# A change to a kernel

A Trainium2 kernel in raw Bass for eight cores. Each change is traced through the code before it is run; then its result is given, and at the end why.

## The inputs

From the reference program:

~~~python
kernel_name = 'mk_hybrid_d1_jaxref_r8_827d92'
~~~

The reference program's inputs, by name, type and shape, before any split over the cores:

~~~text
L0_attn_a_x: float32 [2, 1024, 128]
L0_attn_a_Wq: float32 [128, 128]
L0_attn_a_bq: float32 [128]
L0_attn_a_Wkd: float32 [128, 64]
L0_attn_a_bkd: float32 [64]
L0_attn_a_Wku: float32 [32, 256]
L0_attn_a_bku: float32 [256]
L0_attn_a_Wo: float32 [128, 128]
L0_attn_a_bo: float32 [128]
L0_attn_b_W_q: float32 [128, 128]
L0_attn_b_W_k: float32 [128, 128]
L0_attn_b_W_v: float32 [128, 128]
L0_attn_b_W_o: float32 [128, 128]
L0_attn_b_W_down_kv: float32 [128, 32]
L0_attn_b_W_up_k: float32 [32, 128]
L0_attn_b_W_up_v: float32 [32, 128]
L0_ffn_gate_w: float32 [64, 128]
L0_ffn_gate_bias: float32 [64]
L0_ffn_eg_w: float32 [64, 64, 128]
L0_ffn_eu_w: float32 [64, 64, 128]
L0_ffn_ed_w: float32 [64, 128, 64]
L0_ffn_sg_w: float32 [128, 128]
L0_ffn_su_w: float32 [128, 128]
L0_ffn_sd_w: float32 [128, 128]
~~~

## The kernel

This version passes the check below. Parts that the changes do not touch are left out, as marked.

~~~python
from contextlib import ExitStack
import concourse.bass as bass
from concourse import mybir
F32 = mybir.dt.float32
BF16 = mybir.dt.bfloat16
F16 = mybir.dt.float16
ALU = mybir.AluOpType
ACT = mybir.ActivationFunctionType
AX = mybir.AxisListType
U32 = mybir.dt.uint32
P = 128
B, T, C, H = 2, 1024, 128, 16
D = C // H
CORES = 8
KT = T // P
OWN = B * KT // CORES
PAIRS_OF_TILES = KT // OWN
HG = 4
NG = H // HG
BANK = 512
E, I, TOPK, GROUPS, TOPG = 64, 64, 6, 8, 4
PAIRS = E // 2
LAT = 32
EPS = 1e-5
XS, WS, HS = 16.0, 256.0, 16.0
QS = 16.0
# ... lines 27 to 31 left out
ROWS1, PITCH1 = TERMS * D, 32
# ... lines 33 to 39 left out
    def __init__(self, nc, whole, scope, label, like=None):
        self.nc, self.whole, self.scope, self.label = nc, whole, scope, label
        self.sems, self.like = {}, like.sems if like else {}
    def sem(self, *names):
        for n in names:
            if n not in self.sems:
                self.sems[n] = self.like[n] if n in self.like else \
                    self.whole.enter_context(self.nc.semaphore(f"{n}_{self.label}"))
        made = [self.sems[n] for n in names]
        return made if len(made) > 1 else made[0]
    def sb(self, name, shape, dt):
        return self.scope.enter_context(self.nc.sbuf_tensor(f"{name}_{self.label}", shape, dt))
def clear_semaphores(sp, phases):
    numbers = sorted({s.num for ph in phases for s in ph.sems.values()})
    first = numbers[0]
    for n, after in zip(numbers, numbers[1:] + [None]):
# ... lines 56 to 58 left out
def kernel_program(nc, ins, spread, out):
    with ExitStack() as whole:
        def keep(s, shape, dt):
            return whole.enter_context(nc.sbuf_tensor(s, shape, dt))
        ps = whole.enter_context(nc.psum_tensor("ps", [P, 8 * BANK], F32))
        def bank(i, n=1):
            return ps[:, i * BANK:(i + n) * BANK]
        phases = {}
        def phase(label, scope, like=None):
            phases[label] = Phase(nc, whole, scope, label, phases.get(like))
            return phases[label]
        row = lambda a: a.rearrange("(o n) -> o n", o=1)
        first = {"ident": (ins["ident"], [P, P], F32), "factors": (ins["factors"], [P, 16], F32),
                 "wq": (ins["wq"], [P, NG, P], F32), "qk_bias": (ins["qk_bias"], [P, 4 * NG], F32),
                 "wkd": (ins["wkd"], [P, 2, LROWS], F32), "bkd": (ins["bkd"], [LROWS, 2], F32),
                 "wku": (ins["wku"], [LROWS, NG * P + C], F32),
                 "bv": (row(ins["bv"]).broadcast_to([P, C]), [P, C], F32)}
        later = {"ident_h": (ins["ident_h"], [P, P], F16),
                 "causal": (ins["causal"], [P, BANK], F32),
                 "wo": (ins["wo"], [P, C], F32), "bo": (row(ins["bo"]).broadcast_to([P, C]), [P, C], F32),
                 "gate": (ins["gate_w"], [P, E], F32),
                 "gate_bias": (row(ins["gate_bias"]).broadcast_to([P, E]), [P, E], F32),
                 "pick": (ins["pick"], [P, PICKED, P], F16)}
# ... lines 82 to 87 left out
        x_tok = keep("x_tok", [P, KT, C], F32)
        v_group = keep("v_group", [P, KT, NG, HG, 32], F32)
        wh = keep("wh", [P, PAIRS + 1, 3 * P], F16)
        wl = keep("wl", [P, PAIRS + 1, 3 * P], F16)
        first_loaded, later_loaded, second_loaded = (
            whole.enter_context(nc.semaphore(s)) for s in ("first_loaded", "later_loaded", "second_loaded"))
        attn_first = keep("attn_tok", [P, KT, NG, HG, D], F32)
        with ExitStack() as layer:
            def lb(s, shape, dt):
                return layer.enter_context(nc.sbuf_tensor(s, shape, dt))
            q_stack = lb("q_stack", [P, NG, HG, T], F16)
            k_stack = lb("k_stack", [P, NG, T], F16)
            with ExitStack() as scope:
                x_first = scope.enter_context(nc.sbuf_tensor("x_first", [P, KT, C], F32))
                xnT = scope.enter_context(nc.sbuf_tensor("xnT_1", [P, T], F32))
                q_flat = scope.enter_context(nc.sbuf_tensor("q_flat", [P, NG, T], F16))
                with ExitStack() as norm:
                    norm_phase(nc, phase("norm1", norm), x_first, KT, w, xnT, bank,
                               start=(ins["x"], ins["x_own_order"], x_tok, v_group, first_loaded,
                                      [(w[k], first[k][0]) for k in first], later_loaded,
# ... lines 108 to 116 stand in the diff
            score = layer.enter_context(nc.sbuf_tensor("score", [P, KT, E], F32))
            with ExitStack() as scope:
                xnT = scope.enter_context(nc.sbuf_tensor("xnT_2", [P, T], F32))
                norm_phase(nc, phase("norm2", scope), x_tok, KT, w, xnT, bank, halves=(xh, xl, score),
                           attention=(attn_first, w["wo"]))
            with ExitStack() as scope:
                moe_phase(nc, phase("moe1", scope), w, x_tok, KT, xh, xl, score, wh, wl, bank,
                          loads=(second_loaded, [(w[k], second[k][0]) for k in second]),
                          over=[phases[n] for n in ("norm1", "project1", "attention1")])
        with ExitStack() as layer:
            def lb(s, shape, dt):
                return layer.enter_context(nc.sbuf_tensor(s, shape, dt))
            q_stack = lb("q_stack2", [P, STACKS2, PER2, OWN * P], F16)
            k_stack = lb("k_stack2", [P, STACKS2, KPOS2 * P], F16)
            attn_tok = lb("attn_tok2", [P, OWN, NG, HG, D], F32)
            keys = DecayedKeys(nc, w, lb("wu3", [LROWS, 2, WU2], F16), lb("sides3", [LROWS, 2, KPOS2 * P], F16), k_stack)
            with ExitStack() as scope:
                xnT = attn_first[:, :, :, :, :].rearrange("p t g h d -> p (t g h d)")
                q_flat = scope.enter_context(nc.sbuf_tensor("q_flat2", [P, STACKS2, OWN * P], F16))
# ... lines 136 to 150 left out
def norm_phase(nc, ph, x, tiles, w, xnT, bank, halves=None, attention=None, start=None):
    per = min(4, tiles)
    width = per * P
    chunks = tiles // per
    ident = w["ident"]
# ... lines 156 to 175 left out
    def columns(t):
        return slice(t % per * P, (t % per + 1) * P)
# ... lines 178 to 181 left out
            def _(sp):
                x_tiles = x_in.rearrange("(t p) c -> p t c", p=P)
                for k in range(chunks):
                    sp.dma_start(x[:, part(k), :], x_tiles[:, part(k), :]).then_inc(x_loaded[k], 16)
                for dst, src in first:
                    sp.dma_start(dst.ap(), src).then_inc(first_loaded, 16)
                for dst, src in later:
                    sp.dma_start(dst.ap(), src).then_inc(later_loaded, 16)
                sp.dma_start(x_tok[:, :, :], x_own_order.rearrange("(t p) c -> p t c", p=P)).then_inc(later_loaded, 16)
# ... lines 191 to 230 left out
        def _(pool):
            if start:
                nc.gpsimd.memset(v_group[:, :, :, :, D:D + 1], 1.0)
                nc.gpsimd.memset(v_group[:, :, :, :, D + 1:], 0.0)
            pool.wait_ge(preset, 1)
            for k in range(chunks):
                pool.wait_ge(var_ready, k + 1)
                nc.gpsimd.tensor_tensor(ve[:, 2, part(k)], ve[:, 0, part(k)], ve[:, 1, part(k)], ALU.pow)\
                    .then_inc(rstd_ready, 1)
# ... lines 240 to 296 left out
MQ1, MK1, MQ2, MK2, CK2, MSIDE, MLAT, MLATW, SEL, UNSEL = 0, 1, 2, 3, 4, 5, 6, 7, 8, 8 + PAIRS_OF_TILES
# ... lines 298 to 316 left out
    jobs = [(o, g, k) for o in range(2) for g in range(NG) for k in range(chunks)]
    factors, stacks = w["factors"], (q_flat, k_stack)
# ... lines 319 to 322 left out
        def _(pool):
            clear(nc, q_stack).then_inc(cleared, 1)
        @block.sync
        def _(sp):
            sp.wait_ge(cleared, 1)
            for g in range(NG):
                sp.wait_ge(stacked, (g + 1) * chunks)
                for h in range(HG):
                    rows = slice(PITCH1 * h, PITCH1 * (h + 1))
                    sp.dma_start(q_stack[rows, g, h, :], q_flat[rows, g, :]).then_inc(placed, 16)
            sp.wait_ge(placed, 16 * NG * HG)
# ... lines 334 to 410 left out
def project_second(nc, ph, w, xnT, v_group, q_flat, q_stack, keys, bank):
# ... lines 412 to 414 left out
    wu, sides3, k_stack, pieces = keys.wu, keys.sides3, keys.k_stack, keys.pieces
    kv = ph.sb("kv", [P, T], F32)
    raw = ph.sb("lat_raw", [LROWS, T], F32)
# ... lines 418 to 425 left out
    RING, TAKEN = 6, 3
    taken = ph.sb("k_high_of_low_rows", [P, TAKEN, BANK], F16)
# ... lines 428 to 434 left out
    jobs = keys.jobs(0)
    factors = w["factors"]
# ... lines 437 to 444 left out
    with nc.Block() as block:
        @block.sync
        def _(sp):
            sp.wait_ge(cleared, 1)
            sp.wait_ge(q_stacked, STACKS2)
            for h in range(PER2):
                rows = slice(PITCH2 * h, PITCH2 * (h + 1))
                sp.dma_start(q_stack[rows, :, h, :], q_flat[rows, :, :]).then_inc(placed, 16)
            sp.wait_ge(placed, 16 * PER2)
# ... lines 454 to 535 left out
            def split(c):
                dve.wait_ge(side_taken[c], 1)
                nc.vector.tensor_tensor(sides3[:, :, piece(c)], sides[:, :, piece(c)], side_high[:, :, piece(c)],
                                        ALU.subtract).then_inc(side_split[c], 1)
# ... lines 540 to 565 left out
        def _(pool):
# ... lines 567 to 574 left out
            nc.gpsimd.tensor_tensor(plain3[:, :], raw[:, :], plain_high[:, :], ALU.subtract).then_inc(plain_split, 1)
            for s in range(2 * chunks, STACKS2):
                query(s)
class DecayedKeys:
    TAKEN = 3
    def __init__(self, nc, w, wu, sides3, k_stack):
        self.nc, self.w, self.wu, self.sides3, self.k_stack = nc, w, wu, sides3, k_stack
        self.pieces = [(k * BANK, BANK) for k in range(T // BANK)] + [(T, OWN * P)]
    def jobs(self, g):
        stacks = HG // PER2
        return [(g * stacks + s, c) for c in range(len(self.pieces)) for s in range(stacks)]
    def piece(self, c):
        return slice(self.pieces[c][0], self.pieces[c][0] + self.pieces[c][1])
    def product(self, dst, s, c):
        for side in range(2):
            last = self.nc.tensor.matmul(dst, self.wu[:, side, s * P:(s + 1) * P], self.sides3[:, side, self.piece(c)],
                                         start=side == 0, stop=side == 1)
        return last
# ... lines 593 to 630 stand in the diff
    def __init__(self, w, q_stack, k_stack):
        self.q_stack, self.k_stack = q_stack, k_stack
    def q(self, g, h):
        stack, h = divmod(g * HG + h, PER2)
        return self.q_stack[:, stack, h, :]
    def k(self, g, h):
        return self.k_stack[:, (g * HG + h) // PER2, :]
    def max_row(self, g, h):
        stack, h = divmod(g * HG + h, PER2)
        row = PITCH2 * h + ROWS2
        return self.q_stack[row:row + 1, stack, h, :]
    def units(self):
        units = []
        for h in range(HG):
            for i in range(OWN):
                cut, end = (i + 1) * P, OWN * P
                pieces = [(h, i, 0, cut, 0)]
                if cut < end:
                    pieces.append((h, i, T + cut, T + end, cut))
                pieces.append((h, i, end, BANK, end))
                units.append((pieces, (h, [2 * i], BANK, ("diagonal", ALU.mult, 3 * P - i * P))))
                units.append(([(h, i, BANK, T, 0)], (h, [2 * i + 1], T - BANK, None)))
        return units
    def banks(self):
        own = OWN * P
        before = [(0, 0, 0, own, 0, 0, False), (1, 1, P, own, 0, 0, False)]
        after = [(KT, 0, 0, P, P, P, True), (KT + 1, 1, 0, own, own, own + P, True)]
        whole = [(j, j, 0, own) for j in range(OWN, KT)]
        def at(j, col):
# ... lines 660 to 666 stand in the diff
    Q = QT * P
    NU, NS = len(units), len(steps)
    O_BANKS = -(-Q // BANK)
    o_width = min(Q, BANK)
    o_tiles = o_width // P
    MR = HG * QT
    S_BANKS = scores.s_banks
    ST_BANKS = 8 - S_BANKS - O_BANKS
    O_BANK = 8 - O_BANKS
    PROBS = scores.lag + 2
    prob = ph.sb("prob", [P, PROBS, HG, BANK], F32)
    o_sum = ph.sb("o_sum", [P, Q], F32)
    half_max = ph.sb("half_max", [P, HG, QT, 2], F32)
# ... lines 680 to 708 stand in the diff
    last_of_half = {}
    for a, segs in enumerate(steps):
        for n, seg in enumerate(segs):
            last_of_half[seg[2] // BANK] = (a, n)
    cost = {"ST": 1, "PV": 4, "ON": 1}
    AHEAD = scores.ahead
    EARLY = scores.early
    LAG = scores.lag
    def main_of(g):
        items = []
        for s in range(NS if g < NG else LAG):
            behind = (g, s - LAG) if s >= LAG else (g - 1, s - LAG + NS)
            pv = [("PV", *behind, 0)] if behind[0] >= 0 else []
            st = [("ST", g, s, h) for h in range(HG)] if g < NG else []
            items += st[:2] + pv + st[2:]
            if g and s == LAG:
                items += [("ON", g - 1, o, 0) for o in range(O_BANKS)]
        return items
# ... lines 727 to 733 stand in the diff
    main = [item for g in range(NG) for item in main_of(g)]
    span = sum(cost[m[0]] for m in main) * (NG - 1 - EARLY) / NG
    passed, turn, turned = 0, None, 0
    for item in main:
        upto = min(len(todo), int(AHEAD + (len(todo) - AHEAD) * (passed + cost[item[0]] / 2) / span))
# ... lines 739 to 742 left out
        done = max(done, upto)
# ... lines 744 to 750 left out
    slots = [item for item in order if item[0] in ("S", "K", "MT", "ON")]
    number = {item: n for n, item in enumerate(slots)}
# ... lines 753 to 755 left out
    for item in order:
# ... lines 757 to 760 left out
    def slot_bank(n):
        return bank(n % (S_BANKS + ST_BANKS) if n < NU else n % S_BANKS)
    def slots_before(n):
        return n - (S_BANKS + ST_BANKS) + 1 if n < NU else max(NU, n - S_BANKS + 1)
    def last_turn(g):
        return number["ON", g, O_BANKS - 1, 0] + 1
# ... lines 767 to 792 stand in the diff
                    at = slot_bank(n)
                    if slots_before(n) > 0:
                        pe.wait_ge(slot_free, slots_before(n))
                if kind == "K":
# ... lines 797 to 803 stand in the diff
                                                scores.k(g, h)[:, k0:k1], start=True, stop=True)
                    last.then_inc(slot_full, 1)
                elif kind == "MT":
                    pe.wait_ge(max_ready, g + 1)
                    nc.tensor.transpose(at[0:MR, 0:P], row_max[:, :], ident[:, :]).then_inc(slot_full, 1)
                elif kind == "ON":
                    if a == 0:
                        pe.wait_ge(o_ready, (g + 1) * O_BANKS)
# ... lines 812 to 814 left out
                    last.then_inc(slot_full, 1)
                elif kind == "ST":
                    if a == 0 and b == 0:
                        pe.wait_ge(max_loaded[g], 16 * HG)
# ... lines 819 to 841 left out
        def _(act):
            def copy_out(g):
                act.wait_ge(pv_done, (g + 1) * NS)
                if g:
                    act.wait_ge(slot_full, last_turn(g - 1))
                for o in range(O_BANKS):
                    nc.scalar.activation(o_sum[:, o * o_width:(o + 1) * o_width], bank(O_BANK + o)[:, 0:o_width], ACT.Copy)\
                        .then_inc(o_ready, 1)
            def take_keys(item):
                n, job = number[item], making.index(item)
                act.wait_ge(slot_full, n + 1)
                if job >= keys.TAKEN:
                    act.wait_ge(slot_free, number[making[job - keys.TAKEN]] + 1)
                size = keys.pieces[keys.jobs(item[1])[item[2]][1]][1]
                keys.take(key_taken[:, job % keys.TAKEN, 0:size], slot_bank(n)[:, 0:size]).then_inc(key_taken_ready, 1)
            for g in range(NG):
                for s in range(NS):
                    n = g * NS + s
                    width = sum(q1 - q0 for _, _, q0, q1, _, _, _ in steps[s])
                    if n >= PROBS:
                        act.wait_ge(pv_done, n - PROBS + 1)
                    for h in range(HG):
                        t = n * HG + h
                        for item in made_before["ST", g, s, h]:
                            take_keys(item)
                        act.wait_ge(st_full, t + 1)
                        nc.scalar.activation(prob[:, n % PROBS, h, 0:width], bank(S_BANKS + t % ST_BANKS)[:, 0:width],
# ... lines 869 to 929 stand in the diff
                if kind == "S":
                    h, places, width, table = units[a][1]
                    if g and a == 0:
                        dve.wait_ge(max_ready, g)
                    maxima = half_max[:, h].rearrange("p k x -> p (k x)")
# ... lines 935 to 944 left out
                    last.then_inc(slot_free, 1)
                    if a == NU - 1:
                        dve.wait_ge(slot_free, n + 1)
                        nc.vector.tensor_reduce(row_max[:, :], half_max[:, :, :, :].rearrange("p h k x -> p (h k) x"),
                                                AX.X, ALU.max).then_inc(max_ready, 1)
                elif kind == "K":
# ... lines 951 to 954 left out
                    nc.vector.tensor_tensor(keys.k_stack[:, s, keys.piece(c)], at[:, 0:size],
                                            key_taken[:, job % keys.TAKEN, 0:size], ALU.subtract).then_inc(slot_free, 1)
                elif kind == "MT":
                    nc.vector.tensor_scalar(max_neg[:, g, :], at[0:MR, 0:P], -1.0 / QS ** 2, None, ALU.mult)\
                        .then_inc(slot_free, 1)
                else:
                    view = at[:, 0:o_width].rearrange("p (k h m) -> p k h m", k=o_tiles, h=HG)
                    nc.vector.reciprocal(inverse[:, g, a, :, :], view[:, :, :, D]).then_inc(inverse_ready, 1)
# ... lines 963 to 974 stand in the diff
                for diag, after in diagonals[n % NS]:
                    pool.wait_ge(exp_done, (n + 1) * HG)
                    tile = prob[:, n % PROBS, :, diag:diag + P]
# ... lines 978 to 1002 stand in the diff
    return nc.tensor.matmul(dst, high_w, high, start=False, stop=last)
def moe_phase(nc, ph, w, x_tok, tiles, xh, xl, score, wh, wl, bank, out=None, loads=None, over=()):
    per = min(4, tiles)
    width = per * P
    chunks = tiles // per
    tokens = tiles * P
    SG, SE = 8 - TOPG, 8 - TOPK
    BIG = 1e30
    ident, ident_h = w["ident"], w["ident_h"]
# ... lines 1012 to 1014 left out
    masked = ph.sb("masked", [P, tiles, E + SE], F32)
# ... lines 1016 to 1020 left out
    RING, LAG = 4, 3
# ... lines 1022 to 1033 left out
    order = [PAIRS] + list(range(PAIRS))
    units = [(p, k) for k in range(chunks) for p in order]
    NU, UNITS = len(units), len(order)
# ... lines 1037 to 1042 left out
    turns = []
# ... lines 1044 to 1104 left out
                nc.tensor.matmul(turn_bank("P", u)[:, 0:width], w["pick"][:, p, :], comb[:, chunk(k)], start=True, stop=True)\
# ... lines 1106 to 1247 left out
                nc.vector.tensor_tensor(hidden[:, u % RING, :], turn_bank("P", u)[:, 0:width], gated[:, u % RING, :], ALU.mult)\
# ... lines 1249 to 1269 left out
        def _(pool):
            nc.gpsimd.memset(best[:, :, GROUPS:], BIG).then_inc(filled, 1)
            nc.gpsimd.memset(masked[:, :, E:], BIG).then_inc(filled, 1)
            for u in range(NU):
                pool.wait_ge(high_done, u + 1)
                if u >= RING:
                    pool.wait_ge(down_done, u - RING + 1)
                nc.gpsimd.tensor_tensor(hl[:, u % RING, :], hidden[:, u % RING, :], hh[:, u % RING, :], ALU.subtract)\
                    .then_inc(low_done, 1)
# ... lines 1279 to 1307 left out
        low = np.where(low_rows(kept, HG, PITCH1, TERMS) > 0, rows, np.zeros_like(rows))
# ... lines 1309 to 1325 left out
    experts = np.concatenate([up("L0_ffn_eg_w", "L0_ffn_sg_w"), up("L0_ffn_eu_w", "L0_ffn_su_w"), down], 2)
# ... lines 1327 to 1329 left out
    at = np.arange(P)
    above = (at[None, :] > at[:, None]) * np.float32(BELOW)
    causal = np.zeros((P, BANK), np.float32)
    causal[:, BANK - P:] = above
    shared["causal"] = causal
    diagonal = np.ones((P, 7 * P), np.float32)
# ... lines 1336 to 1348 left out
        places = list(range(PAIRS_OF_TILES))
        places[0], places[own] = places[own], places[0]
# ... lines 1351 to 1354 left out
        before = np.concatenate([np.full(n, j <= own) for j in places] + [np.zeros(n)])
# ... lines 1356 to 1359 left out
        factors = np.zeros((P, 16), np.float32)
# ... lines 1361 to 1371 left out
    ins = {key[3:]: nc.dram_tensor(key, a.shape, mybir.dt.from_np(a.dtype), kind="ExternalInput").ap()
           for key, a in feeds[0].items()}
# ... lines 1374 to 1378 left out
~~~

## The check

Each version is built for the chip and then run in the instruction-level simulator with its race detector on. The run must end, and the outputs must be finite and agree with the reference within bounds. A version can fail by a data race, a semaphore race, a deadlock, NaN or inf, wrong values, a read of memory that it has not written, or a refusal by the build. The simulator fills memory that was never written with NaN and refuses most reads of bytes that still belong to an earlier tile. The race detector takes semaphore waits and drains, with what follows from them, as order. Queue order serves between TensorE's matmuls and transposes, except in the row-tile case below; on another engine it does not order a compute instruction's write after an earlier compute instruction's read, whatever the distance. It also counts as data races, when nothing orders them, two engines on one PSUM bank and 32-partition quadrant, reads included; two matmuls from different row tiles of one tiling mode into one bank and quadrant; and two Pool instructions in which different Q7 cores both read or both write the same 16 partitions, the cores being counted from each operand's start partition. A wait on an engine's compute instruction covers its earlier compute instructions. Most reads of SBUF or PSUM bytes last written under another tensor's name are refused, padding included.

## Change 1, to the kernel above

~~~diff
--- before.py
+++ after.py
@@ -108,9 +108,8 @@
                                       [(w[k], later[k][0]) for k in later]))
                 project_first(nc, phase("project1", scope), w, xnT, v_group, q_flat, q_stack, k_stack, bank)
             with ExitStack() as scope:
-                attention_phase(nc, phase("attention1", scope), CausalScores(w, q_stack, k_stack), w, v_group,
-                                attn_first, bank, later=(later_loaded, len(later)),
-                                aside=(ins["experts"], wh, wl, x_tok))
+                causal_attention(nc, phase("attention1", scope), w, q_stack, k_stack, v_group, attn_first, bank,
+                                 (later_loaded, 16 * (len(later) + 1)), (ins["experts"], wh, wl, x_tok))
         w |= {key: keep(f"w_{key}", shape, dt) for key, (_, shape, dt) in second.items()}
         with ExitStack() as layer:
             xh, xl = (layer.enter_context(nc.sbuf_tensor(s, [P, T], F16)) for s in ("xh", "xl"))
@@ -593,38 +592,334 @@
     def take(self, dst, src):
         return self.nc.scalar.activation(dst, src, ACT.Identity, scale=self.w["factors"][:, MK2:MK2 + 1],
                                          bias=self.w["factors"][:, CK2:CK2 + 1])
-class CausalScores:
-    query_tiles, scale = KT, D ** -0.5 / QS ** 2
-    s_banks, ahead, early, lag = 3, 12, 0.6, 2
-    def __init__(self, w, q_stack, k_stack):
+class CausalBlocks:
+    HALF = KT // 2
+    def __init__(self, q_stack, k_stack):
         self.q_stack, self.k_stack = q_stack, k_stack
-    def q(self, g, h):
-        return self.q_stack[:, g, h, :]
-    def k(self, g, h):
-        return self.k_stack[:, g, :]
-    def max_row(self, g, h):
-        row = PITCH1 * h + ROWS1
-        return self.q_stack[row:row + 1, g, h, :]
-    def units(self):
-        half = KT // 2
+    def blocks(self):
+        return [(half, g) for half in range(2) for g in range(NG)]
+    def columns(self, half):
+        return slice(half * BANK, (half + 1) * BANK)
+    def max_row(self, b):
+        half, g = self.blocks()[b]
+        return [self.q_stack[PITCH1 * h + ROWS1:PITCH1 * h + ROWS1 + 1, g, h, self.columns(half)] for h in range(HG)]
+    def units(self, half):
         units = []
         for h in range(HG):
-            for i in range(half):
-                n = (i + 1) * P
-                ends = [(i, 0, 0), (i + half, BANK, 1)]
-                for some in ([ends] if 2 * n <= BANK else [ends[:1], ends[1:]]):
-                    pieces = [(h, tile, k0, k0 + n, x * n) for x, (tile, k0, _) in enumerate(some)]
-                    places = [2 * tile + part for tile, _, part in some]
-                    units.append((pieces, (h, places, n, ("causal", ALU.add, BANK - n))))
-            for i in range(half, KT):
-                units.append(([(h, i, 0, BANK, 0)], (h, [2 * i], BANK, None)))
+            if half:
+                units += [[(h, i, 0, BANK, 0, False)] for i in range(self.HALF)]
+            for some in ([3], [0, 2]):
+                col, pieces = 0, []
+                for i in some:
+                    n = (i + 1) * P
+                    pieces.append((h, i, half * BANK, n, col, True))
+                    col += n
+                units.append(pieces)
+            if h % 2:
+                units.append([(h - 1, 1, half * BANK, 2 * P, 0, True), (h, 1, half * BANK, 2 * P, 2 * P, True)])
         return units
-    def banks(self):
-        def seg(j, half, col):
-            q0 = max(j * P, half * BANK)
-            return j, j, q0, (half + 1) * BANK, col, col if q0 == j * P else None, False
-        return [[seg(0, 0, 0)], [seg(0, 1, 0)], [seg(1, 1, 0)], [seg(2, 1, 0)], [seg(3, 1, 0)], [seg(4, 1, 0)],
-                [seg(1, 0, 0), seg(3, 0, 384)], [seg(2, 0, 0), seg(6, 1, 256)], [seg(5, 1, 0), seg(7, 1, 384)]]
+    def steps(self, half):
+        h4 = range(HG)
+        first = half * self.HALF
+        before = [[[(h, j, 0, BANK, 0)] for h in h4] for j in range(first + 1)]
+        return before + [[[(h, first + 1, P, BANK, 0), (h, first + 3, 3 * P, BANK, 3 * P)] for h in h4],
+                         [[(h + x, first + 2, 2 * P, BANK, 2 * P * x) for x in range(2)] for h in h4[::2]]]
+def causal_attention(nc, ph, w, q_stack, k_stack, v_group, attn_tok, bank, later, aside):
+    ident = w["ident"]
+    plan = CausalBlocks(q_stack, k_stack)
+    blocks, HALF = plan.blocks(), plan.HALF
+    NB = len(blocks)
+    MR = HG * HALF
+    scale = D ** -0.5 / QS ** 2
+    S_BANKS, ST_BANKS, O_BANK = 3, 3, 6
+    LAG, AHEAD, RATE = 2, 14, 1.3
+    PROBS = LAG + 2
+    JUNK = S_BANKS + ST_BANKS
+    prob = ph.sb("prob", [P, PROBS, HG, BANK], F32)
+    o_sum = ph.sb("o_sum", [P, 2, BANK], F32)
+    half_max = ph.sb("half_max", [P, HG, HALF, 2], F32)
+    row_max = ph.sb("row_max", [P, MR], F32)
+    max_neg = ph.sb("max_neg", [MR, NB, P], F16)
+    inverse = ph.sb("inverse", [P, NB, HALF, HG], F32)
+    junk = ph.sb("junk", [P, JUNK, BANK], BF16)
+    experts, wh, wl, x_tok = aside
+    attn = ph.sb("attn_first_order", [P, KT, NG, HG, D], F32)
+    partial = ph.sb("partial", [P, 2, 3 * PAIRS_OF_TILES - 2, OWN, HG, D], F32)
+    BATCH = 3
+    BATCHES = (PAIRS + 1) // BATCH
+    raw = ph.sb("raw_weights", [P, 2, BATCH * 3 * P], F32)
+    (slot_full, slot_free, st_full, exp_done, pv_done, o_ready, max_ready, inverse_ready, preset, selected, raw_high,
+     raw_times, raw_low) = ph.sem(
+        "slot_full", "slot_free", "st_full", "exp_done", "pv_done", "o_ready", "max_ready", "inverse_ready", "preset",
+        "selected", "raw_high", "raw_times", "raw_low")
+    moved = [ph.sem(f"moved_by_{e}") for e in ("dve", "pool")]
+    max_loaded = [ph.sem(f"max_loaded{b}") for b in range(NB)]
+    raw_loaded = [ph.sem(f"raw_loaded{b}") for b in range(2)]
+    def halves_of(b):
+        part = slice(b * BATCH, (b + 1) * BATCH)
+        return (h[:, part, :].rearrange("p e n -> p (e n)") for h in (wh, wl))
+    steps = [(b, s, some) for b, (half, g) in enumerate(blocks) for s, some in enumerate(plan.steps(half))]
+    NS = len(steps)
+    at_step = {(b, s): n for n, (b, s, _) in enumerate(steps)}
+    steps_of = [len(plan.steps(half)) for half, g in blocks]
+    last_step = [at_step[b, steps_of[b] - 1] for b in range(NB)]
+    exps_before = [0]
+    for _, _, some in steps:
+        exps_before.append(exps_before[-1] + len(some))
+    def diagonal(n):
+        b, s, some = steps[n]
+        first = blocks[b][0] * HALF
+        if s < first:
+            return []
+        tiles = prob[:, n % PROBS]
+        if s == first:
+            return [tiles[:, :, 0:P]]
+        if s == first + 1:
+            return [tiles[:, :, 0:P], tiles[:, :, 3 * P:4 * P]]
+        return [tiles[:, 0:2, :].rearrange("p i (x c) -> p (i x) c", x=2)[:, :, 0:P]]
+    selects_before = [0]
+    for n in range(NS):
+        selects_before.append(selects_before[-1] + len(diagonal(n)))
+    def cost(n):
+        return sum(4 if len(some) == HG else 2 for some in [steps[n][2]]) + len(steps[n][2])
+    order = [("S", 0, u, 0) for u in range(len(plan.units(0)))] + [("MT", 0, 0, 0)]
+    todo = []
+    for b in range(1, NB):
+        todo += [("S", b, u, 0) for u in range(len(plan.units(blocks[b][0])))] + [("MT", b, 0, 0)]
+    span = sum(cost(n) for n in range(NS)) / RATE
+    done, passed = 0, 0.0
+    def catch_up(needed=0):
+        nonlocal done
+        upto = max(needed, min(len(todo), int(AHEAD + (len(todo) - AHEAD) * passed / span)))
+        some = todo[done:max(done, upto)]
+        done = max(done, upto)
+        return some
+    order += catch_up()
+    for n in range(NS + LAG):
+        items = [("ST", n, i, 0) for i in range(len(steps[n][2]) if n < NS else 0)]
+        if n >= LAG:
+            items[2:2] = [("PV", n - LAG, 0, 0)]
+            if n - LAG - 1 in last_step:
+                items.append(("ON", steps[n - LAG - 1][0], 0, 0))
+        for item in items:
+            first = item[0] == "ST" and steps[n][0] and steps[n][1] == 0
+            order += catch_up(todo.index(("MT", steps[n][0], 0, 0)) + 1 if first else 0)
+            order.append(item)
+            passed += {"ST": 1, "PV": 4, "ON": 1}[item[0]]
+    order.append(("ON", NB - 1, 0, 0))
+    slots = [item for item in order if item[0] in ("S", "MT", "ON")]
+    number = {item: n for n, item in enumerate(slots)}
+    NU = len(plan.units(0))
+    def slot_bank(n):
+        return bank(n % (S_BANKS + ST_BANKS) if n < NU else n % S_BANKS)
+    def slots_before(n):
+        return n - (S_BANKS + ST_BANKS) + 1 if n < NU else max(NU, n - S_BANKS + 1)
+    def batch_step(k):
+        return 3 * k + 2
+    with nc.Block() as block:
+        @block.sync
+        def _(sp):
+            def load(b):
+                if b >= 2:
+                    sp.wait_ge(raw_low, b - 1)
+                sp.dma_start(raw[:, b % 2, :], experts[:, b * BATCH * 3 * P:(b + 1) * BATCH * 3 * P])\
+                    .then_inc(raw_loaded[b % 2], 16)
+            for k in range(2):
+                load(k)
+            loads = 2
+            for b in range(NB):
+                sp.wait_ge(slot_free, number["MT", b, 0, 0] + 1)
+                for h, row in enumerate(plan.max_row(b)):
+                    sp.dma_start(row, max_neg[h * HALF:(h + 1) * HALF, b, :]).then_inc(max_loaded[b], 16)
+                while loads < BATCHES and batch_step(loads - 2) <= last_step[b] - 3:
+                    load(loads)
+                    loads += 1
+        @block.tensor
+        def _(pe):
+            pe.wait_ge(*later)
+            for kind, a, u, _ in order:
+                if kind in ("S", "MT", "ON"):
+                    n = number[kind, a, u, 0]
+                    at = slot_bank(n)
+                    if slots_before(n) > 0:
+                        pe.wait_ge(slot_free, slots_before(n))
+                if kind == "S":
+                    half, g = blocks[a]
+                    for h, i, k0, width, col, _ in plan.units(half)[u]:
+                        t = half * HALF + i
+                        last = nc.tensor.matmul(at[:, col:col + width], q_stack[:, g, h, t * P:(t + 1) * P],
+                                                k_stack[:, g, k0:k0 + width], start=True, stop=True)
+                    last.then_inc(slot_full, 1)
+                elif kind == "MT":
+                    pe.wait_ge(max_ready, a + 1)
+                    nc.tensor.transpose(at[0:MR, 0:P], row_max[:, :], ident[:, :]).then_inc(slot_full, 1)
+                elif kind == "ON":
+                    pe.wait_ge(o_ready, a + 1)
+                    for q in range(HALF):
+                        last = nc.tensor.transpose(at[:, q * P:(q + 1) * P], o_sum[:, a % 2, q * P:(q + 1) * P], ident[:, :])
+                    last.then_inc(slot_full, 1)
+                elif kind == "ST":
+                    b, s, some = steps[a]
+                    half, g = blocks[b]
+                    if s == 0 and u == 0:
+                        pe.wait_ge(max_loaded[b], 16 * HG)
+                    t = exps_before[a] + u
+                    if t >= ST_BANKS:
+                        pe.wait_ge(exp_done, t - ST_BANKS + 1)
+                    dst = bank(S_BANKS + t % ST_BANKS)
+                    for h, j, q0, q1, col in some[u]:
+                        last = nc.tensor.matmul(dst[:, col:col + q1 - q0], k_stack[:, g, j * P:(j + 1) * P],
+                                                q_stack[:, g, h, half * BANK + q0:half * BANK + q1], start=True, stop=True)
+                    last.then_inc(st_full, 1)
+                else:
+                    b, s, some = steps[a]
+                    half, g = blocks[b]
+                    if s == 0 and b >= 2:
+                        pe.wait_ge(o_ready, b - 1)
+                    pe.wait_ge(exp_done, exps_before[a + 1])
+                    if selects_before[a + 1]:
+                        pe.wait_ge(selected, selects_before[a + 1])
+                    parts = [[(h, i, j, q0, q1, col) for i, segs in enumerate(some) for h, j, q0, q1, col in segs if j == jj]
+                             for jj in dict.fromkeys(j for segs in some for _, j, *_ in segs)]
+                    for part in parts:
+                        for h, i, j, q0, q1, col in part:
+                            last = nc.tensor.matmul(
+                                bank(O_BANK + b % 2)[32 * h:32 * h + 32, q0:q1], v_group[:, j, g, h, :],
+                                prob[:, a % PROBS, i, col:col + q1 - q0], start=j == 0,
+                                stop=a in last_step, skip_group_check=True)
+                    last.then_inc(pv_done, 1)
+        @block.scalar
+        def _(act):
+            def copy_out(b):
+                act.wait_ge(pv_done, last_step[b] + 1)
+                if b >= 2:
+                    act.wait_ge(slot_full, number["ON", b - 2, 0, 0] + 1)
+                nc.scalar.activation(o_sum[:, b % 2, :], bank(O_BANK + b % 2), ACT.Copy).then_inc(o_ready, 1)
+            for n, (b, s, some) in enumerate(steps):
+                width = sum(q1 - q0 for _, _, q0, q1, _ in some[0])
+                if n >= PROBS:
+                    act.wait_ge(pv_done, n - PROBS + 1)
+                for i in range(len(some)):
+                    t = exps_before[n] + i
+                    act.wait_ge(st_full, t + 1)
+                    nc.scalar.activation(prob[:, n % PROBS, i, 0:width], bank(S_BANKS + t % ST_BANKS)[:, 0:width],
+                                         ACT.Exp, scale=scale).then_inc(exp_done, 1)
+                if n - LAG in last_step:
+                    copy_out(steps[n - LAG][0])
+                for k in range(BATCHES):
+                    if batch_step(k) == n:
+                        act.wait_ge(raw_loaded[k % 2], 16 * (k // 2 + 1))
+                        nc.scalar.activation(next(halves_of(k)), raw[:, k % 2, :], ACT.Copy, scale=WS).then_inc(raw_high, 1)
+            copy_out(NB - 1)
+        def pair(of, g, j):
+            return of[:, j * OWN:(j + 1) * OWN, g].rearrange("p t h d -> p t (h d)")
+        def kept(g, j):
+            return partial[:, g == NG - 1, j].rearrange("p t h d -> p t (h d)")
+        def own_order(pool, g):
+            n = PAIRS_OF_TILES
+            def times(to, j, factor):
+                return nc.gpsimd.tensor_scalar(to, pair(attn, g, j), w["factors"][:, factor:factor + 1], None, ALU.mult)
+            if g:
+                pool.wait_ge(moved[1], n * g)
+            for j in range(n):
+                times(kept(g, j), j, SEL + j)
+            for j in range(1, n):
+                times(kept(g, n - 1 + j), j, UNSEL + j)
+                last = times(kept(g, 2 * n - 2 + j), 0, SEL + j)
+            last.then_inc(moved[1], 1)
+            pool.wait_ge(moved[1], n * g + 1)
+            for j in range(1, n):
+                nc.gpsimd.tensor_tensor(pair(attn_tok, g, j), kept(g, n - 1 + j), kept(g, 2 * n - 2 + j), ALU.add)
+                nc.gpsimd.tensor_tensor(kept(g, j) if j < n - 1 else pair(attn_tok, g, 0), kept(g, j - 1), kept(g, j),
+                                        ALU.add).then_inc(moved[1], 1)
+                pool.wait_ge(moved[1], n * g + 1 + j)
+        @block.vector
+        def _(dve):
+            dve.wait_ge(*later)
+            nc.vector.memset(half_max[:, :, :, :], -3e38).then_inc(preset, 1)
+            dve.wait_ge(preset, 1)
+            turns = 0
+            def own_order_of_last(dve):
+                g, n = NG - 1, PAIRS_OF_TILES
+                def plus(to, j, factor, to_add):
+                    return nc.vector.scalar_tensor_tensor(
+                        out=to, in0=pair(attn, g, j), scalar=w["factors"][:, factor:factor + 1], in1=to_add,
+                        op0=ALU.mult, op1=ALU.add)
+                def times(to, j, factor):
+                    return nc.vector.tensor_scalar(to, pair(attn, g, j), w["factors"][:, factor:factor + 1], None, ALU.mult)
+                for j in range(1, n):
+                    times(kept(g, n - 1 + j), j, UNSEL + j)
+                times(kept(g, 0), 0, SEL).then_inc(moved[0], 1)
+                dve.wait_ge(moved[0], 1)
+                for j in range(1, n):
+                    plus(pair(attn_tok, g, j), 0, SEL + j, kept(g, n - 1 + j))
+                    plus(kept(g, j) if j < n - 1 else pair(attn_tok, g, 0), j, SEL + j, kept(g, j - 1)).then_inc(moved[0], 1)
+                    dve.wait_ge(moved[0], 1 + j)
+            for n, (kind, b, u, _) in enumerate(slots):
+                at = slot_bank(n)
+                dve.wait_ge(slot_full, n + 1)
+                half, g = blocks[b]
+                if kind == "S":
+                    units = plan.units(half)
+                    if b and u == 0:
+                        dve.wait_ge(max_ready, b)
+                    for h, i, k0, width, col, masked in units[u]:
+                        place = half_max[:, h, i, masked:masked + 1]
+                        if masked:
+                            last = nc.vector.tensor_tensor_reduce(
+                                out=junk[:, n % JUNK, col:col + width], in0=at[:, col:col + width],
+                                in1=w["causal"][:, BANK - width:BANK], scale=1.0, scalar=-3e38, op0=ALU.add, op1=ALU.max,
+                                accum_out=place)
+                        else:
+                            last = nc.vector.tensor_reduce(place, at[:, 0:width].rearrange("p (i w) -> p i w", w=width),
+                                                           AX.X, ALU.max)
+                    last.then_inc(slot_free, 1)
+                    if u == len(units) - 1:
+                        dve.wait_ge(slot_free, n + 1)
+                        nc.vector.tensor_reduce(row_max[:, :], half_max[:, :, :, :].rearrange("p h k x -> p (h k) x"),
+                                                AX.X, ALU.max).then_inc(max_ready, 1)
+                elif kind == "MT":
+                    nc.vector.tensor_scalar(max_neg[:, b, :], at[0:MR, 0:P], -1.0 / QS ** 2, None, ALU.mult)\
+                        .then_inc(slot_free, 1)
+                else:
+                    view = at.rearrange("p (k h m) -> p k h m", k=HALF, h=HG)
+                    nc.vector.reciprocal(inverse[:, b, :, :], view[:, :, :, D]).then_inc(inverse_ready, 1)
+                    turns += 1
+                    dve.wait_ge(inverse_ready, turns)
+                    nc.vector.tensor_tensor(
+                        attn[:, half * HALF:(half + 1) * HALF, g, :, :], view[:, :, :, 0:D],
+                        inverse[:, b, :, :].rearrange("p k (h o) -> p k h o", o=1).broadcast_to([P, HALF, HG, D]),
+                        ALU.mult).then_inc(slot_free, 1)
+                    if b == NB - 1:
+                        dve.wait_ge(slot_free, n + 1)
+                        own_order_of_last(dve)
+        @block.gpsimd
+        def _(pool):
+            def select(n):
+                for tile in diagonal(n):
+                    pool.wait_ge(exp_done, exps_before[n + 1])
+                    nc.gpsimd.affine_select(tile, tile, pattern=[[0, HG], [1, P]], compare_op=ALU.is_ge, fill=0.0,
+                                            base=0, channel_multiplier=-1).then_inc(selected, 1)
+            def split(k):
+                high, low = halves_of(k)
+                pool.wait_ge(raw_high, k + 1)
+                nc.gpsimd.tensor_scalar(raw[:, k % 2, :], raw[:, k % 2, :], WS, None, ALU.mult).then_inc(raw_times, 1)
+                pool.wait_ge(raw_times, k + 1)
+                nc.gpsimd.tensor_tensor(low, raw[:, k % 2, :], high, ALU.subtract).then_inc(raw_low, 1)
+            def order_group(g):
+                pool.wait_ge(slot_free, number["ON", NG + g, 0, 0] + 1)
+                own_order(pool, g)
+            pool.wait_ge(*later)
+            nc.gpsimd.tensor_tensor(x_tok[:, :, :], x_tok[:, :, :],
+                                    w["bo"][:, :].rearrange("p (o c) -> p o c", o=1).broadcast_to([P, KT, C]),
+                                    ALU.add)
+            for n, (b, s, _) in enumerate(steps):
+                select(n)
+                if b > NG and s == LAG + 2:
+                    order_group(b - 1 - NG)
+                for k in range(BATCHES):
+                    if batch_step(k) == n:
+                        split(k)
 class DecayedScores:
     query_tiles, scale = OWN, C ** -0.5 / QS ** 2
     s_banks, ahead, early, lag = 3, 13, 0.9, 2
@@ -660,7 +955,7 @@
             return whole[j - OWN] + (col, None, False)
         return [[before[0], after[1]], [before[1], after[0], at(2, own)], [at(3, 0), at(4, own)],
                 [at(5, 0), at(6, own)], [at(7, 0)]]
-def attention_phase(nc, ph, scores, w, v_group, attn_tok, bank, later=None, aside=None, keys=None):
+def attention_phase(nc, ph, scores, w, v_group, attn_tok, bank, keys):
     ident = w["ident"]
     units, steps = scores.units(), scores.banks()
     QT = scores.query_tiles
@@ -680,29 +975,14 @@
     row_max = ph.sb("row_max", [P, MR], F32)
     max_neg = ph.sb("max_neg", [MR, NG, P], F16)
     inverse = ph.sb("inverse", [P, NG, O_BANKS, o_tiles, HG], F32)
-    attn = attn_tok
-    if aside:
-        experts, wh, wl, x_tok = aside
-        attn = ph.sb("attn_first_order", [P, KT, NG, HG, D], F32)
-        partial = ph.sb("partial", [P, 2, 3 * PAIRS_OF_TILES - 2, OWN, HG, D], F32)
-        BATCH = 3
-        BATCHES = (PAIRS + 1) // BATCH
-        raw = ph.sb("raw_weights", [P, 2, BATCH * 3 * P], F32)
-        def halves_of(b):
-            part = slice(b * BATCH, (b + 1) * BATCH)
-            return (h[:, part, :].rearrange("p e n -> p (e n)") for h in (wh, wl))
     JUNK = S_BANKS + ST_BANKS
     junk = ph.sb("junk", [P, JUNK, BANK], BF16)
-    if keys:
-        key_taken = ph.sb("k_high_of_low_rows", [P, keys.TAKEN, BANK], F16)
+    key_taken = ph.sb("k_high_of_low_rows", [P, keys.TAKEN, BANK], F16)
     key_taken_ready = ph.sem("key_taken_ready")
-    (slot_full, slot_free, st_full, exp_done, pv_done, o_ready, max_ready, inverse_ready, preset,
-     raw_high, raw_times, raw_low, selected) = ph.sem(
-        "slot_full", "slot_free", "st_full", "exp_done", "pv_done", "o_ready", "max_ready",
-        "inverse_ready", "preset", "raw_high", "raw_times", "raw_low", "selected")
-    moved = [ph.sem(f"moved_by_{e}") for e in ("dve", "pool")]
+    (slot_full, slot_free, st_full, exp_done, pv_done, o_ready, max_ready, inverse_ready, preset, selected) = ph.sem(
+        "slot_full", "slot_free", "st_full", "exp_done", "pv_done", "o_ready", "max_ready", "inverse_ready", "preset",
+        "selected")
     max_loaded = [ph.sem(f"max_loaded{g}") for g in range(NG)]
-    raw_loaded = [ph.sem(f"raw_loaded{b}") for b in range(2)]
     diagonals = [[(diag, after) for *_, diag, after in segs if diag is not None] for segs in steps]
     def selections(n):
         return sum(len(diagonals[i % NS]) for i in range(n))
@@ -727,7 +1007,7 @@
     order = [("S", 0, u, 0) for u in range(NU)] + [("MT", 0, 0, 0)]
     todo = []
     for g in range(1, NG):
-        todo += [("K", g, j, 0) for j in range(len(keys.jobs(g)) if keys else 0)]
+        todo += [("K", g, j, 0) for j in range(len(keys.jobs(g)))]
         todo += [("S", g, u, 0) for u in range(NU)]
     order += todo[:AHEAD]
     done = AHEAD
@@ -767,26 +1047,12 @@
     with nc.Block() as block:
         @block.sync
         def _(sp):
-            if aside:
-                def load(b):
-                    if b >= 2:
-                        sp.wait_ge(raw_low, b - 1)
-                    sp.dma_start(raw[:, b % 2, :], experts[:, b * BATCH * 3 * P:(b + 1) * BATCH * 3 * P])\
-                        .then_inc(raw_loaded[b % 2], 16)
-                for b in range(2):
-                    load(b)
             for g in range(NG):
                 sp.wait_ge(slot_free, number["MT", g, 0, 0] + 1)
                 for h in range(HG):
                     sp.dma_start(scores.max_row(g, h), max_neg[h * QT:(h + 1) * QT, g, :]).then_inc(max_loaded[g], 16)
-                if aside:
-                    for b in range(2, BATCHES):
-                        if 2 * b // (NS - 1) == g:
-                            load(b)
         @block.tensor
         def _(pe):
-            if later:
-                pe.wait_ge(later[0], 16 * (later[1] + 1))
             for kind, g, a, b in order:
                 if kind in ("S", "K", "MT", "ON"):
                     n = number[kind, g, a, b]
@@ -797,7 +1063,7 @@
                     s, c = keys.jobs(g)[a]
                     keys.product(at[:, 0:keys.pieces[c][1]], s, c).then_inc(slot_full, 1)
                 elif kind == "S":
-                    if keys and g and a == 0:
+                    if g and a == 0:
                         pe.wait_ge(slot_free, number[[item for item in making if item[1] == g][-1]] + 1)
                     for h, i, k0, k1, col in units[a][0]:
                         last = nc.tensor.matmul(at[:, col:col + k1 - k0], scores.q(g, h)[:, i * P:(i + 1) * P],
@@ -869,61 +1135,12 @@
                                              ACT.Exp, scale=scores.scale).then_inc(exp_done, 1)
                     if s == LAG - 1 and g:
                         copy_out(g - 1)
-                    b = (n - 2) // 2
-                    if aside and 0 <= b < BATCHES:
-                        if n % 2 == 0:
-                            act.wait_ge(raw_loaded[b % 2], 16 * (b // 2 + 1))
-                            nc.scalar.activation(raw[:, b % 2, :], raw[:, b % 2, :], ACT.Copy, scale=WS)\
-                                .then_inc(raw_times, 1)
-                        else:
-                            act.wait_ge(raw_times, b + 1)
-                            nc.scalar.activation(next(halves_of(b)), raw[:, b % 2, :], ACT.Copy).then_inc(raw_high, 1)
             copy_out(NG - 1)
-        def pair(of, g, j):
-            return of[:, j * OWN:(j + 1) * OWN, g].rearrange("p t h d -> p t (h d)")
-        def kept(g, j):
-            return partial[:, g == NG - 1, j].rearrange("p t h d -> p t (h d)")
-        def own_order(pool, g):
-            n = PAIRS_OF_TILES
-            def times(to, j, factor):
-                return nc.gpsimd.tensor_scalar(to, pair(attn, g, j), w["factors"][:, factor:factor + 1], None, ALU.mult)
-            if g:
-                pool.wait_ge(moved[1], n * g)
-            for j in range(n):
-                times(kept(g, j), j, SEL + j)
-            for j in range(1, n):
-                times(kept(g, n - 1 + j), j, UNSEL + j)
-                last = times(kept(g, 2 * n - 2 + j), 0, SEL + j)
-            last.then_inc(moved[1], 1)
-            pool.wait_ge(moved[1], n * g + 1)
-            for j in range(1, n):
-                nc.gpsimd.tensor_tensor(pair(attn_tok, g, j), kept(g, n - 1 + j), kept(g, 2 * n - 2 + j), ALU.add)
-                nc.gpsimd.tensor_tensor(kept(g, j) if j < n - 1 else pair(attn_tok, g, 0), kept(g, j - 1), kept(g, j),
-                                        ALU.add).then_inc(moved[1], 1)
-                pool.wait_ge(moved[1], n * g + 1 + j)
         @block.vector
         def _(dve):
-            if later:
-                dve.wait_ge(later[0], 16 * (later[1] + 1))
             nc.vector.memset(half_max[:, :, :, :], -3e38).then_inc(preset, 1)
             dve.wait_ge(preset, 1)
             turns = 0
-            def own_order_of_last(dve):
-                g, n = NG - 1, PAIRS_OF_TILES
-                def plus(to, j, factor, to_add):
-                    return nc.vector.scalar_tensor_tensor(
-                        out=to, in0=pair(attn, g, j), scalar=w["factors"][:, factor:factor + 1], in1=to_add,
-                        op0=ALU.mult, op1=ALU.add)
-                def times(to, j, factor):
-                    return nc.vector.tensor_scalar(to, pair(attn, g, j), w["factors"][:, factor:factor + 1], None, ALU.mult)
-                for j in range(1, n):
-                    times(kept(g, n - 1 + j), j, UNSEL + j)
-                times(kept(g, 0), 0, SEL).then_inc(moved[0], 1)
-                dve.wait_ge(moved[0], 1)
-                for j in range(1, n):
-                    plus(pair(attn_tok, g, j), 0, SEL + j, kept(g, n - 1 + j))
-                    plus(kept(g, j) if j < n - 1 else pair(attn_tok, g, 0), j, SEL + j, kept(g, j - 1)).then_inc(moved[0], 1)
-                    dve.wait_ge(moved[0], 1 + j)
             for n, (kind, g, a, b) in enumerate(slots):
                 at = slot_bank(n)
                 dve.wait_ge(slot_full, n + 1)
@@ -963,12 +1180,9 @@
                     turns += 1
                     dve.wait_ge(inverse_ready, turns)
                     nc.vector.tensor_tensor(
-                        attn[:, a * o_tiles:(a + 1) * o_tiles, g, :, :], view[:, :, :, 0:D],
+                        attn_tok[:, a * o_tiles:(a + 1) * o_tiles, g, :, :], view[:, :, :, 0:D],
                         inverse[:, g, a, :, :].rearrange("p k (h o) -> p k h o", o=1).broadcast_to([P, o_tiles, HG, D]),
                         ALU.mult).then_inc(slot_free, 1)
-                    if aside and a == O_BANKS - 1 and g == NG - 1:
-                        dve.wait_ge(slot_free, n + 1)
-                        own_order_of_last(dve)
         @block.gpsimd
         def _(pool):
             def select(n):
@@ -978,25 +1192,8 @@
                     sign = -1 if after else 1
                     nc.gpsimd.affine_select(tile, tile, pattern=[[0, HG], [sign, P]], compare_op=ALU.is_ge, fill=0.0,
                                             base=-1 if after else 0, channel_multiplier=-sign).then_inc(selected, 1)
-            def split(b):
-                high, low = halves_of(b)
-                pool.wait_ge(raw_high, b + 1)
-                nc.gpsimd.tensor_tensor(low, raw[:, b % 2, :], high, ALU.subtract).then_inc(raw_low, 1)
-            def order_group(g):
-                pool.wait_ge(slot_free, number["ON", g, O_BANKS - 1, 0] + 1)
-                own_order(pool, g)
-            if aside:
-                pool.wait_ge(later[0], 16 * (later[1] + 1))
-                nc.gpsimd.tensor_tensor(x_tok[:, :, :], x_tok[:, :, :],
-                                        w["bo"][:, :].rearrange("p (o c) -> p o c", o=1).broadcast_to([P, KT, C]),
-                                        ALU.add)
             for n in range(NG * NS):
                 select(n)
-                if aside:
-                    if n % NS == LAG + 1 and n > NS:
-                        order_group(n // NS - 1)
-                    if n >= 3 and n % 2 and (n - 3) // 2 < BATCHES:
-                        split((n - 3) // 2)
 def split_product(nc, dst, high_w, low_w, high, low, first, last):
     nc.tensor.matmul(dst, high_w, low, start=first, stop=False)
     nc.tensor.matmul(dst, low_w, high, start=False, stop=False)
~~~

### Trace

1. The diff by hunk.
- Call site: layer 1 uses `causal_attention`, with `later` as a ready (semaphore, value) pair.
- `CausalScores` becomes `CausalBlocks`: 8 blocks of (half, g), each with 512 queries.
- New `causal_attention`: S slots in banks 0-2 (0-5 at first), ST in 3-5, outputs in 6 and 7 by `b % 2`; rings `prob` (4), `junk` (6), `o_sum` (2), `raw` (2); eight `max_loaded`.
- `attention_phase` loses the `aside`, `later` and no-keys paths; its `sem` list shrinks.

2. Schedule sizes. `steps(0)` has 1 + 2 = 3 steps and `steps(1)` has 5 + 2 = 7, so NS = 40 and `last_step` = 2, 5, 8, 11, 18, 25, 32, 39. `units(0)` has 2 per head plus one per odd head, so NU = 10; `units(1)` has 26. BATCHES = 11 and `batch_step` runs 2, 5, ..., 32, inside 40.

3. Coverage. Half 0: j=0 over 0:512, j=1 over 128:512, j=3 over 384:512, j=2 over 256:512. Half 1 has keys 0 to 4 in full, then 5 and 7, then 6. Diagonal columns: 0:128 at s = first; 0:128 and 384:512 next; then `(i x) c` gives four heads with the first 128 of each 256. All match the segments' `col`. `-p + c >= 0` keeps keys not after the query. Every step's exp width is 512, and the last step has two units, so `prob[.., 2:4]` is neither written nor read there.

4. Do maxima cover the same? Masked units are i=3, (0,2), and the pair with i=1 for two heads; widths sum to 512 each. The mask slice `causal[:, BANK-width:]` ends in the triangle. Half 1 adds four unmasked units per head. Half 0 leaves place 0 at the preset -3e38, and half 1 comes later and writes both places. `places` are [P,1] and every element has a writer.

5. Slot banks. Slots 0-9 use n%6; MT0 is slot 10 and waits `slot_free` 10. Slot 11 (bank 2) waits 10, slot 13 (bank 1, after slot 10) waits 11. Could ST hit bank 3 while VectorE still reads it? The first ST waits `max_loaded[0]`, which follows MT0's `slot_free`, which follows all ten. Later ST waits `exp_done` t-2. No collision of engines follows.

6. VectorE hazards. `half_max` is overwritten at `b and u == 0` only after `max_ready` b; the reduce waits `slot_free` n+1. `row_max` is rewritten by block b after the queue's wait for the full of MT b-1, so its PE read is over. `junk` repeats six slots later, where PE's fill has already waited for the earlier slot, and columns within a unit are disjoint. The PSUM tensor input is one per instruction (`in1` is SBUF). The ON tail waits `inverse_ready` before the product.

7. Output banks. j=0 carries `start` and covers all 512 columns of each head's quadrant; afterwards bits stay set, so the rest accumulates, as the Trainium skill's PSUM page describes (first_mm clears bank × quadrant, later writes add). Head h lies in partitions 32h, a separate quadrant. `stop` only on the last step has no hardware effect by that page. Block b≥2 starts after `o_ready` b-1, so block b-2 is copied out. `copy_out(b)` rewrites `o_sum[b%2]` after ON(b-2) is full. ScalarE reads one bank while PE writes the other.

8. Does order close on itself? In step n, PV(n-2) sits after two STs; `copy_out(b)` follows the exps of step last+2; ON follows at step last+3. Block 0: copy at step 4, ON at 5, and block 2's PV begins at PE step 8. The last block: the loop ends at n=41, so ON(7) is added after it and `copy_out(7)` after the steps. Each is emitted once. `catch_up` forces MT b ahead of block b's first ST.

9. SP queue: can a load delay a max row forever? Loads per block: b=1 load 2; b=2 load 3; b=3 load 4; b=4 loads 5,6; b=5 loads 7,8; b=6 loads 9,10. Load 2 waits `raw_low` 1 from step 2, and `max_loaded[2]` is wanted at step 6. Load 6 waits `raw_low` 5 from step 14, which needs `max_loaded[4]`, already issued; `max_loaded[5]` is wanted at 19. Load 10 waits 9 from step 26, needing `max_loaded[6]`, issued before it; block 7 starts at 33. Each batch is issued before ScalarE's wait: batch 2 at step 8 follows MT1, batch 9 at 29 follows MT6. No cycle.

10. `raw`. ScalarE reads it and raises `raw_high`; Pool waits k+1, scales in place, waits `raw_times`, subtracts, raises `raw_low`; SP reloads only then. `raw_loaded[k%2]` gets its next 16 only after the earlier wait has passed. Scaling by 256 is exact, so high and low equal those of the old order. Pool touches only SBUF.

11. Max rows. `max_neg[4h:4h+4, b]` is 4×128 into 1×512, equal counts. The DMA writes columns of its half only, after that block's S products; the other half's S reads other columns. ST waits 64 on its own semaphore.

12. Pool reorder. At b=5,6,7, s=4 (step 23 first) it waits for ON of block 4+g, placed at PE step 21; block g's earlier half is covered by the same count. `moved[1]` rises 4 per group. Group 3 is moved by VectorE after slot ON(7), following its `slot_free` wait. Selection counts: PV waits `selects_before[a+1]`, and Pool raises one per tile, before that step's later jobs.

13. Space and names. `max_neg` grows 1,024 to 2,048 bytes, `half_max` and `row_max` shrink, the rest is equal. Semaphores grow by four `max_loaded`; the total is not printed. `key_taken_ready` is now first made by the second layer, starting unused. The second call's lines are left out, but it has keys, and the kept body uses no removed name in print.

14. Weighing: no fault found. The riskiest new access is the two-bank output with its reuse, closed by `pe.wait_ge(o_ready, b - 1)` and the ON wait in `copy_out`; next is the SP queue, closed by issuing each block's rows before its loads. What remains is unseen: the semaphore total and the hidden lines. The forecast is a pass.

Verdict before the run: it passes the check (chance of passing: 82 in 100).

### Result

The version passed the check. It also gave the right result on a Trainium2 chip.

## Why change 1 passed

A near version deadlocked:

~~~text
DeadlockException: Deadlock detected!
simulate(): machine quiescent with 33 timeline(s) still parked — deadlock:
  core 0 I-1561: parked on SemWait { wait: SyncWait { sync_type: semaphore, id: 136, ant_name: Some("st_full_attention1"), wait_mode: sem_ge_imm, wait_value: Some(41), wait_reg: None }, receive_overhead_ns: 8 }
  core 0 I-2010: parked on SemWait { wait: SyncWait { sync_type: semaphore, id: 134, ant_name: Some("slot_full_attention1"), wait_mode: sem_ge_imm, wait_value: Some(68), wait_reg: None }, receive_overhead_ns: 7 }
[cut]
~~~

From that version to this one:

~~~diff
--- before.py
+++ after.py
@@ -633,5 +633,5 @@
     scale = D ** -0.5 / QS ** 2
     S_BANKS, ST_BANKS, O_BANK = 3, 3, 6
-    LAG, AHEAD, RATE = 2, 8, 1.2
+    LAG, AHEAD, RATE = 2, 14, 1.3
     PROBS = LAG + 2
     JUNK = S_BANKS + ST_BANKS
@@ -689,7 +689,7 @@
     span = sum(cost(n) for n in range(NS)) / RATE
     done, passed = 0, 0.0
-    def catch_up():
+    def catch_up(needed=0):
         nonlocal done
-        upto = min(len(todo), int(AHEAD + (len(todo) - AHEAD) * passed / span))
+        upto = max(needed, min(len(todo), int(AHEAD + (len(todo) - AHEAD) * passed / span)))
         some = todo[done:max(done, upto)]
         done = max(done, upto)
@@ -703,5 +703,6 @@
                 items.append(("ON", steps[n - LAG - 1][0], 0, 0))
         for item in items:
-            order += catch_up()
+            first = item[0] == "ST" and steps[n][0] and steps[n][1] == 0
+            order += catch_up(todo.index(("MT", steps[n][0], 0, 0)) + 1 if first else 0)
             order.append(item)
             passed += {"ST": 1, "PV": 4, "ON": 1}[item[0]]
~~~

The easiest place to break is PE's in-order stream. The first ST of block b waits `max_loaded[b]`, which SP issues only after MT b's `slot_free`; if MT b stands later in `order`, nothing can move. This rule comes from the code.

The near version's constants reproduce its message. Before block 4's first ST (step 12), `passed` is 40 STs + 10 PVs × 4 + 3 ONs = 83, and `span` is 288 / 1.2 = 240. So `catch_up` reached int(8 + 133 × 83 / 240) = 53 of 141 todo items, while MT 4 is item 60. With 11 slots for block 0 and 3 ONs, 67 slots stood ahead. That fits the parked waits `slot_full` 68 (likely VectorE) and `st_full` 41 (likely ScalarE, as t = 40 is that ST). PE is then likely parked on `max_loaded[4]`, in the part cut away.

Here `catch_up(todo.index(("MT", steps[n][0], 0, 0)) + 1 if first else 0)` guarantees MT b. By recount `AHEAD = 14` and `RATE = 1.3` already reach 61 at block 4, and the floor binds at no block; it protects other constants.

The trace in hindsight. Step 8 decided it: "`catch_up` forces MT b ahead of block b's first ST" names the guarantee, though without counting items. The count shows that the new constants alone give 61 against the 60 needed at block 4, and suffice for blocks 1 to 3 and 5 to 7 too.

Step 14 ranked the output banks and the SP queue as riskiest; the near version broke at the MT and ST order instead. Step 9's load numbers recount correctly. Step 13 rested on left-out lines for the semaphore total and the second layer; the pass settles both for this build and run.

To carry over. When a change merges two work lists into one in-order engine stream by a rate, count at each block's first consumer how many items the rate has placed, and check that the producer it waits for is among them or forced there.
